# A change to a kernel

A Trainium2 kernel in raw Bass. Each change is traced through the code before it is run; then its result is given, and at the end why.

## The reference

~~~python
import numpy as np
import jax
import jax.numpy as jnp
def _softmax(x, axis=-1):
    return jax.nn.softmax(x, axis=axis)
def _gelu(x):
    return jax.nn.gelu(x, approximate=True)
def _silu(x):
    return jax.nn.silu(x)
def _sigmoid(x):
    return jax.nn.sigmoid(x)
def _layernorm(x, axis=-1, eps=1e-05):
    m = jnp.mean(x, axis=axis, keepdims=True)
    v = jnp.var(x, axis=axis, keepdims=True)
    return (x - m) / jnp.sqrt(v + eps)
def _scatter_add(tgt, idx, src, axis=0):
    return tgt.at[idx].add(src)
def _segment_sum(src, seg, n):
    return jax.ops.segment_sum(src, seg, n)
kernel_name = 'mk_adaln_d1_jaxref_r4_6dfda8'
def setup_inputs(seed: int=0):
    np.random.seed(seed)
    _w = jnp.asarray
    def _L0_attn_setup():
        import jax, jax.numpy as jnp
        import numpy as np
        N_HEADS = 16
        EMBED = 256
        HEAD = EMBED // N_HEADS
        key = jax.random.key(seed)
        k1, k2, k3, k4, k5 = jax.random.split(key, 5)
        x = jax.random.normal(k1, (2, 512, EMBED), dtype=jnp.float32)
        s_in = 1.0 / np.sqrt(EMBED)
        W_qkv = jax.random.uniform(k2, (3 * EMBED, EMBED), minval=-s_in, maxval=s_in, dtype=jnp.float32)
        b_qkv = jax.random.uniform(k3, (3 * EMBED,), minval=-s_in, maxval=s_in, dtype=jnp.float32)
        W_out = jax.random.uniform(k4, (EMBED, EMBED), minval=-s_in, maxval=s_in, dtype=jnp.float32)
        b_out = jax.random.uniform(k5, (EMBED,), minval=-s_in, maxval=s_in, dtype=jnp.float32)
        return {'x': x, 'W_qkv': W_qkv, 'b_qkv': b_qkv, 'W_out': W_out, 'b_out': b_out}
    _L0_attn_in = _L0_attn_setup()
    def _L0_ffn_setup():
        import jax, jax.numpy as jnp
        import numpy as np
        B, S, D, H = (8, 256, 256, 1024)
        E, R = (3, 8)
        SCALING = 1.0 / R
        def _mole(x, W, b, A, Bm, Rw):
            gates = jax.nn.softmax(jnp.einsum('bsd,de->bse', x, Rw), axis=-1)
            base = jnp.einsum('bsd,dh->bsh', x, W) + b
            z = jnp.einsum('bsd,edr->ebsr', x, A)
            zg = z * jnp.transpose(gates, (2, 0, 1))[..., None]
            lora = jnp.einsum('ebsr,erh->bsh', zg, Bm)
            return base + SCALING * lora
        key = jax.random.key(seed)
        ks = jax.random.split(key, 12)
        s = lambda k, shape, scale: jax.random.normal(k, shape, dtype=jnp.float32) * scale
        return {'x': s(ks[0], (B, S, D), 1.0), 'W1': s(ks[1], (D, H), D ** (-0.5)), 'b1': jnp.zeros((H,), jnp.float32), 'A1': s(ks[2], (E, D, R), D ** (-0.5)), 'B1': s(ks[3], (E, R, H), 0.0) + s(ks[4], (E, R, H), R ** (-0.5)), 'R1': s(ks[5], (D, E), D ** (-0.5)), 'W2': s(ks[6], (H, D), H ** (-0.5)), 'b2': jnp.zeros((D,), jnp.float32), 'A2': s(ks[7], (E, H, R), H ** (-0.5)), 'B2': s(ks[8], (E, R, D), R ** (-0.5)), 'R2': s(ks[9], (H, E), H ** (-0.5))}
    _L0_ffn_in = _L0_ffn_setup()
    _L0_c = _w((lambda *s: np.random.randn(*s).astype(np.float32) * 0.05)(2, 256))
    _L0_wmod = _w((lambda *s: np.random.randn(*s).astype(np.float32) * 0.05)(256, 6 * 256) * 256 ** (-0.5))
    _d = {'L0_attn_x': _L0_attn_in['x'], 'L0_attn_W_qkv': _L0_attn_in['W_qkv'], 'L0_attn_b_qkv': _L0_attn_in['b_qkv'], 'L0_attn_W_out': _L0_attn_in['W_out'], 'L0_attn_b_out': _L0_attn_in['b_out'], 'L0_ffn_W1': _L0_ffn_in['W1'], 'L0_ffn_b1': _L0_ffn_in['b1'], 'L0_ffn_A1': _L0_ffn_in['A1'], 'L0_ffn_B1': _L0_ffn_in['B1'], 'L0_ffn_R1': _L0_ffn_in['R1'], 'L0_ffn_W2': _L0_ffn_in['W2'], 'L0_ffn_b2': _L0_ffn_in['b2'], 'L0_ffn_A2': _L0_ffn_in['A2'], 'L0_ffn_B2': _L0_ffn_in['B2'], 'L0_ffn_R2': _L0_ffn_in['R2'], 'L0_c': _L0_c, 'L0_wmod': _L0_wmod}
    _x0 = _d['L0_attn_x']
    _d['L0_attn_x'] = jax.random.normal(jax.random.fold_in(jax.random.key(seed), 1), (2, 2048, 256), dtype=_x0.dtype)
    del _x0
    return _d
def reference(L0_attn_x, L0_attn_W_qkv, L0_attn_b_qkv, L0_attn_W_out, L0_attn_b_out, L0_ffn_W1, L0_ffn_b1, L0_ffn_A1, L0_ffn_B1, L0_ffn_R1, L0_ffn_W2, L0_ffn_b2, L0_ffn_A2, L0_ffn_B2, L0_ffn_R2, L0_c, L0_wmod):
    def _L0_attn_ref(x, W_qkv, b_qkv, W_out, b_out):
        import jax, jax.numpy as jnp
        import numpy as np
        N_HEADS = 16
        EMBED = 256
        HEAD = EMBED // N_HEADS
        n, seq_len, _ = x.shape
        qkv = x @ W_qkv.T + b_qkv
        q, k, v = jnp.split(qkv, 3, axis=2)
        def heads(t):
            return t.reshape(n, seq_len, N_HEADS, HEAD).transpose(0, 2, 1, 3)
        q, k, v = (heads(q), heads(k), heads(v))
        logits = jnp.einsum('bhqd,bhkd->bhqk', q, k) / jnp.sqrt(jnp.float32(HEAD))
        causal = jnp.tril(jnp.ones((seq_len, seq_len), dtype=bool))
        logits = jnp.where(causal[None, None], logits, -jnp.inf)
        attn = jax.nn.softmax(logits, axis=-1)
        o = jnp.einsum('bhqk,bhkd->bhqd', attn, v)
        o = o.transpose(0, 2, 1, 3).reshape(n, seq_len, EMBED)
        return o @ W_out.T + b_out
    def _L0_ffn_ref(x, W1, b1, A1, B1, R1, W2, b2, A2, B2, R2):
        import jax, jax.numpy as jnp
        import numpy as np
        B, S, D, H = (8, 256, 256, 1024)
        E, R = (3, 8)
        SCALING = 1.0 / R
        def _mole(x, W, b, A, Bm, Rw):
            gates = jax.nn.softmax(jnp.einsum('bsd,de->bse', x, Rw), axis=-1)
            base = jnp.einsum('bsd,dh->bsh', x, W) + b
            z = jnp.einsum('bsd,edr->ebsr', x, A)
            zg = z * jnp.transpose(gates, (2, 0, 1))[..., None]
            lora = jnp.einsum('ebsr,erh->bsh', zg, Bm)
            return base + SCALING * lora
        h = _mole(x, W1, b1, A1, B1, R1)
        h = jax.nn.relu(h)
        return _mole(h, W2, b2, A2, B2, R2)
    x = L0_attn_x
    mod = (_silu(L0_c) @ L0_wmod).reshape(L0_c.shape[0], 6, 1, -1)
    sa, ca, ga, sb, cb, gb = (mod[:, 0], mod[:, 1], mod[:, 2], mod[:, 3], mod[:, 4], mod[:, 5])
    ga = (2 * (ga >= 0) - 1) * jnp.maximum(jnp.abs(ga), 0.25)
    gb = (2 * (gb >= 0) - 1) * jnp.maximum(jnp.abs(gb), 0.25)
    h = _layernorm(x, axis=-1) * (1 + ca) + sa
    x = x + ga * _L0_attn_ref(h, L0_attn_W_qkv, L0_attn_b_qkv, L0_attn_W_out, L0_attn_b_out)
    h = _layernorm(x, axis=-1) * (1 + cb) + sb
    x = x + gb * _L0_ffn_ref(h, L0_ffn_W1, L0_ffn_b1, L0_ffn_A1, L0_ffn_B1, L0_ffn_R1, L0_ffn_W2, L0_ffn_b2, L0_ffn_A2, L0_ffn_B2, L0_ffn_R2)
    return x
_drawn_inputs = setup_inputs
def setup_inputs(seed=0):
    import zlib
    import numpy as np
    out = dict(_drawn_inputs(seed))
    spreads = {'L0_ffn_b1': (0.0, 0.469), 'L0_ffn_b2': (0.0, 1.518)}
    factors = {'L0_attn_W_qkv': 8.0,
     'L0_attn_b_qkv': 8.0,
     'L0_attn_W_out': 6.946,
     'L0_attn_b_out': 27.97,
     'L0_ffn_A1': 3.677,
     'L0_ffn_B1': 3.716,
     'L0_ffn_R1': 7.047,
     'L0_ffn_A2': 3.802,
     'L0_ffn_B2': 3.921,
     'L0_ffn_R2': 6.618}
    for name, (base, spread) in spreads.items():
        noise = np.random.default_rng([zlib.crc32(name.encode()), seed]).standard_normal(out[name].shape)
        drawn = base * np.exp(spread * noise) if base else spread * noise
        out[name] = jnp.asarray(drawn.astype(out[name].dtype))
    for name, factor in factors.items():
        out[name] = (out[name] * factor).astype(out[name].dtype)
    return out
~~~

## The kernel

This version passes the check below. Parts that the changes do not touch are left out, as marked.

~~~python
import collections
from contextlib import ExitStack
import concourse.bass as bass
from concourse import mybir
P = 128
F32 = mybir.dt.float32
F32R = mybir.dt.float32r
BF16 = mybir.dt.bfloat16
ALU = mybir.AluOpType
ACT = mybir.ActivationFunctionType
AX = mybir.AxisListType.X
B, S, D = 2, 2048, 256
# ... lines 13 to 22 left out
NEG = -3.0e38
BLK = 512
NJ = S // BLK
NCHUNK = B * NJ
GH = 4
NG = NH // GH
UNITS = [(0, J, g) for J in range(NJ - 1) for g in range(NG)]
UNITS += [unit for g in range(NG) for unit in ((0, NJ - 1, g), (1, 0, g))]
UNITS += [(1, J, g) for J in range(1, NJ) for g in range(NG)]
NU = len(UNITS)
FIRST = [sum(4 * (J + 1) for _, J, _ in UNITS[:u]) for u in range(NU + 1)]
NSTEP = FIRST[-1]
LAST_UNIT = [max(u for u, (b, J, _) in enumerate(UNITS) if NJ * b + J == c) for c in range(NCHUNK)]
DONE = [FIRST[u + 1] for u in LAST_UNIT]
STEP = [(u, t) for u, (_, J, _) in enumerate(UNITS) for t in range(4 * (J + 1))]
TB = 256
TT = TB // P
NBLK = T // TB
ROWS = 3 * HD
ST_ROWS = ROWS + 2
K_BUFS, Q_BUFS, V_BUFS, P_BUFS, FX_BUFS = 7, 3, 6, 3, 3
PV_LAG = 2
MAX_LEAD = 3
LOAD_LEAD = 3
A_SLOTS, M_BANK, M_BANKS, O_BANK = 2, 4, 3, 7
S_START = [-26, -22, -15, -7, 10, 20, 48, 56, 64, 74, 112, 126, 172, 180, 212, 226]
F_START = [28, 48, 64, 84, 122, 146, 186, 198, 210, 222, 234, 246, 268, 282, 327, 328]
D_START = [done + (5 if done < NSTEP else 3) for done in DONE]
S_CHAIN = [("s_load", 0), ("s_stat", 1), ("s_xhat", 1), ("s_turn", 1), ("s_qk0", 2), ("s_qk1", 1), ("s_v", 1),
           ("s_store", 2)]
# ... lines 53 to 63 left out
def place():
    when, taken = {}, set()
    for chain, starts in ((S_CHAIN, S_START), (D_CHAIN, D_START), (F_CHAIN, F_START)):
        for n, start in enumerate(starts):
# ... lines 68 to 80 left out
BEGIN, END = min(S_START) - 1, max(WHEN.values()) + 3
# ... lines 82 to 88 left out
def unit_pairs(u):
    J = UNITS[u][1]
    full = [(c, i, slice(p, p + 1), BLK, False) for c in range(J) for i in range(4) for p in range(2)]
    diagonal = []
    for r in range(4):
        together = 2 if r < 2 else 1
        diagonal += [(J, r, slice(p, p + together), (r + 1) * P, True) for p in range(0, 2, together)]
    return full + diagonal
PAIRS = [unit_pairs(u) for u in range(NU)]
K_BLOCKS = [(u, c) for u, (_, J, _) in enumerate(UNITS) for c in range(J + 1)]
K_SLOT = {block: kb % K_BUFS for kb, block in enumerate(K_BLOCKS)}
K_ROUND = {block: kb // K_BUFS for kb, block in enumerate(K_BLOCKS)}
# ... lines 101 to 107 left out
def pair_steps():
    at = {s: [] for s in range(BEGIN - 1, END)}
    todo = []
    for u, (b, J, _) in enumerate(UNITS):
        for k, pair in enumerate(PAIRS[u]):
            free = [stored(b, J), stored(b, pair[0]), keys_free(K_BLOCKS.index((u, pair[0]))) + 2]
            free += [FIRST[u - Q_BUFS + 1] + 2] if u >= Q_BUFS else []
# ... lines 115 to 117 left out
    for s in range(begin, NSTEP):
        due, rate = 0, 0.0
        for n, (_, end, _, _) in enumerate(todo):
# ... lines 121 to 135 left out
def groups(s):
    pairs = PAIRS_AT[s]
    half = (len(pairs) + 1) // 2
    return pairs[:half], pairs[half:]
def maxima_banks():
    at, used, last = {}, [0] * M_BANKS, M_BANKS - 1
    def take(name):
        nonlocal last
        last = (last + 1) % M_BANKS
# ... lines 145 to 158 left out
def key_loads():
    at = {s: [] for s in range(BEGIN - 1, END)}
    for kb, (u, c) in enumerate(K_BLOCKS):
        need = min(STEP_OF_PAIR[u, k] for k, pair in enumerate(PAIRS[u]) if pair[0] == c)
        step = max(need - LOAD_LEAD, keys_free(kb))
        b, J, _ = UNITS[u]
# ... lines 165 to 168 left out
def query_loads():
    at = {s: [] for s in range(BEGIN - 1, END)}
    for u in range(NU):
        need = STEP_OF_PAIR[u, 0]
        step = max(need - LOAD_LEAD, FIRST[u - Q_BUFS + 1] if u >= Q_BUFS else BEGIN)
        b, J, _ = UNITS[u]
        assert WHEN["s_store", 2 * (NJ * b + J) + 1] < step < need, (u, step, need)
# ... lines 176 to 178 left out
def build_program(nc, x, cT, wmod, wqkvT, bqkv, bv, woutT, bout, w1, b1, ar1, bl1, w2, b2, ar2, bl2, out):
    q_rows = nc.dram_tensor("q_rows", [B, NH, ROWS, S], F32, kind="Internal").ap()
    k_rows = nc.dram_tensor("k_rows", [B, NH, ROWS, S], F32, kind="Internal").ap()
    o_rows = nc.dram_tensor("o_rows", [NCHUNK, NH, 32, BLK], F32, kind="Internal").ap()
    r_rows = nc.dram_tensor("r_rows", [NCHUNK, NH, BLK], F32, kind="Internal").ap()
    with ExitStack() as whole:
        def sb(ctx, name, shape, dt=F32):
            return ctx.enter_context(nc.sbuf_tensor(name, shape, dt))
        def sem(name):
            return whole.enter_context(nc.semaphore(name))
        def sems(name, count):
            return [sem(f"{name}{q}") for q in range(count)]
        def pair_of(ctx, name, shape):
            return tuple(sb(ctx, f"{name}_{x}", shape, F32R) for x in ("hi", "lo"))
        ps = whole.enter_context(nc.psum_tensor("ps", [P, 8, BLK], F32))
        w1_p = pair_of(whole, "w1", [P, KC, FF])
        w2_p = pair_of(whole, "w2", [P, FC, D + ZP])
        wout_p = pair_of(whole, "wout", [P, KC, D])
        wqkv_p = pair_of(whole, "wqkv", [P, KC, 3 * D])
        ar1_p = pair_of(whole, "ar1", [P, KC, ZP])
        bl1_s = sb(whole, "bl1_s", [LR, FF], F32R)
        bl2_s = sb(whole, "bl2_s", [LR, D], F32R)
        bq_sb = sb(whole, "bq_sb", [P, 2 * KC])
        bv_sb = sb(whole, "bv_sb", [P, D])
        gates = sb(whole, "gates", [P, 2, B, D])
        boutg = sb(whole, "boutg", [P, B, D])
        b2g = sb(whole, "b2g", [P, B, D])
        mod = sb(whole, "mod", [P, B, 4, KC])
        ident = sb(whole, "ident", [P, P])
        pick = sb(whole, "pick", [P, 3, P], BF16)
        mask_k = sb(whole, "mask_k", [P, 3, P], BF16)
        mask_q = sb(whole, "mask_q", [P, 3, P], BF16)
        mhalf = sb(whole, "mhalf", [P, TT])
        kst = sb(whole, "kst", [P, K_BUFS, 2, BLK], F32R)
        prob = sb(whole, "prob", [P, P_BUFS, GH, BLK])
        sx = sb(whole, "sx", [P, 2, TT, D])
        raw = prob[:].rearrange("p n h x -> p (n h x)")
        w1_full = raw[:, 0:KC * FF].rearrange("p (k n) -> p k n", k=KC)
        w2_full = raw[:, KC * FF:KC * FF + FC * (D + ZP)].rearrange("p (k n) -> p k n", k=FC)
        x_in = x.rearrange("(n t p) d -> n p t d", t=TT, p=P)
        out_rows = out.rearrange("(n t p) d -> n p t d", t=TT, p=P)
        c_in, wmod_in, wqkv_in, rows_in, ffn_in = (
            sem(n) for n in ("c_in", "wmod_in", "wqkv_in", "rows_in", "ffn_in"))
        zeroed, highs, cols_done, rows_done = (sem(n) for n in ("zeroed", "highs", "cols_done", "rows_done"))
        exp_c, dve0, pool0, tables, scaled = (sem(n) for n in ("exp_c", "dve0", "pool0", "tables", "scaled"))
        sx_in = sems("sx_in", 2)
        with ExitStack() as tmp, nc.Block() as block:
# ... lines 226 to 230 left out
            zeros = sb(tmp, "zeros", [P, P])
# ... lines 232 to 246 left out
            def _(sp):
                sp.dma_start(c_sb[:], cT.rearrange("(k p) b -> p k b", p=P)).then_inc(c_in, 16)
                sp.dma_start(wmod_sb[:], wmod.rearrange("(k p) n -> p k n", p=P)).then_inc(wmod_in, 16)
                sp.dma_start(wqkv_sb[:], wqkvT.rearrange("(k p) n -> p k n", p=P)).then_inc(wqkv_in, 16)
                for n in range(2):
                    sp.dma_start(sx[:, n], x_in[n]).then_inc(sx_in[n], 16)
                sp.wait_ge(zeroed, 4)
                for dst, src in row_loads:
                    sp.dma_start(dst, src).then_inc(rows_in, 16)
                for dst, src in ((w1_full, w1), (w2_full[:, :, 0:D], w2), (w2_full[:, :, D:D + ZC], ar2)):
                    sp.dma_start(dst, src.rearrange("(k p) n -> p k n", p=P)).then_inc(ffn_in, 16)
            @block.gpsimd
            def _(pool):
                pool.memset(ones[:], 1.0).then_inc(pool0, 1)
                pool.memset(zeros[:], 0.0).then_inc(pool0, 1)
                pool.memset(mhalf[:], -0.5).then_inc(tables, 1)
                pool.wait_ge(pool0, 2)
                pool.affine_select(out=ident[:], in_=ones[:], compare_op=ALU.is_equal, fill=0.0, base=0,
                                   pattern=[[-1, P]], channel_multiplier=1).then_inc(tables, 1)
                for w in range(3):
                    off = 64 * (w - 1)
                    pool.affine_select(out=pick[:, w], in_=ones[:], compare_op=ALU.is_equal, fill=0.0, base=off,
                                       pattern=[[-1, P]], channel_multiplier=1).then_inc(tables, 1)
                    pool.affine_select(out=mask_k[:, w], in_=zeros[:], compare_op=ALU.is_ge, fill=NEG, base=-off,
                                       pattern=[[1, P]], channel_multiplier=-1).then_inc(tables, 1)
                    pool.affine_select(out=mask_q[:, w], in_=zeros[:], compare_op=ALU.is_ge, fill=NEG, base=off,
                                       pattern=[[-1, P]], channel_multiplier=1).then_inc(tables, 1)
                for a in range(2):
                    pool.wait_ge(tables, 11 + a)
                    pool.memset(kst[64 * a + 32:64 * a + 64].rearrange("p n h x -> p (n h x)").bitcast(F32), 1.0).then_inc(tables, 1)
            @block.scalar
            def _(act):
                act.wait_ge(c_in, 16)
                act.activation(ec[:], c_sb[:], ACT.Exp, scale=-1.0).then_inc(exp_c, 1)
                act.wait_ge(scaled, 1)
                act.copy(wqkv_p[0][:], wqkv_sb[:]).then_inc(highs, 1)
                act.wait_ge(rows_in, 16 * len(row_loads))
                act.copy(wout_p[0][:], wout_sb[:]).then_inc(highs, 1)
                act.copy(ar1_p[0][:], ar1_sb[:]).then_inc(highs, 1)
                for full, stack in ((bl1_sb, bl1_s), (bl2_sb, bl2_s)):
                    act.copy(stack[:], full[:]).then_inc(highs, 1)
            @block.tensor
            def _(pe):
                pe.wait_ge(dve0, 3)
                pe.wait_ge(wmod_in, 16)
                for v, i in enumerate((1, 0, 4, 3)):
                    for m in range(KC):
                        for k in range(KC):
                            col = i * D + m * P
                            last = pe.matmul(ps[:, 0, (v * KC + m) * B:(v * KC + m + 1) * B],
# ... lines 297 to 300 left out
                for v, i in enumerate((2, 5)):
                    for b in range(B):
                        for k in range(KC):
                            last = pe.matmul(ps[:, 1 + v, b * D:(b + 1) * D], silu_wide[:, k, b, :],
# ... lines 305 to 308 left out
            def _(dve):
# ... lines 310 to 330 left out
                cols = ps[:, 0, 0:4 * KC * B].rearrange("p (v m b) -> p v m b", v=4, m=KC)
# ... lines 332 to 338 left out
                for n, (full, (hi, lo)) in enumerate(splits[1:]):
                    dve.wait_ge(highs, n + 2)
                    link(dve.tensor_tensor(lo[:], full[:], hi[:].bitcast(F32), ALU.subtract))
                for n, (full, stack) in enumerate(((bl1_sb, bl1_s), (bl2_sb, bl2_s))):
                    dve.wait_ge(highs, len(splits) + n + 1)
                    low = slice(32, 32 + ER + 1)
                    link(dve.tensor_tensor(stack[low], full[low], stack[low].bitcast(F32), ALU.subtract))
                dve.wait_ge(rows_done, 1)
                for v in range(2):
                    link(dve.tensor_copy(gates[:, v].rearrange("p b d -> p (b d)"), ps[:, 1 + v, :]))
        PASSES = ((0, 0), (0, 1), (1, 0))
        QK_DMAS, FO_DMAS = 2 * 3 * KC, 2 * KC
        qst = sb(whole, "qst", [P, Q_BUFS, 2, BLK], F32R)
        vw = sb(whole, "vw", [P, V_BUFS, BLK // P, NH, HD + 1])
# ... lines 353 to 356 left out
        o_sb = sb(whole, "o_sb", [P, BLK])
        den = sb(whole, "den", [P, BLK * NH // P])
# ... lines 359 to 374 left out
        yg = sb(whole, "yg", [P, TT, D])
        f_stats = sb(whole, "f_stats", [P, TT, 6])
        f_mv = sb(whole, "f_mv", [P, TT, 2])
        f_root = sb(whole, "f_root", [P, 4, TT])
        fz = sb(whole, "fz", [P, 2, TT, ZP])
        gmax = sb(whole, "gmax", [P, 2, TT])
        gexp = sb(whole, "gexp", [P, 2, TT, E])
        gsum = sb(whole, "gsum", [P, 2, TT])
        zf = sb(whole, "zf", [P, 2, TT, ER])
        zg = sb(whole, "zg", [P, 2, TT, LR])
        zgT = [sb(whole, f"zgT{v}", [LR, TB], F32R) for v in range(2)]
        a_full, a_free = sem("a_full"), sem("a_free")
        m_full, m_free = sems("m_full", M_BANKS), sems("m_free", M_BANKS)
        k_in, q_in, m_in = sems("k_in", K_BUFS), sems("q_in", Q_BUFS), sems("m_in", Q_BUFS)
        pv_done, o_out, o_stored = sem("pv_done"), sem("o_out"), sem("o_stored")
        m_parts, o_zero, v_ones = sem("m_parts"), sem("o_zero"), sem("v_ones")
        dve_c, pool_c, w_high, split_done, gated, zg_zero, s_rooted, f_rooted = (
            sem(n) for n in ("dve_c", "pool_c", "w_high", "split_done", "gated", "zg_zero", "s_rooted", "f_rooted"))
        svar_done, sxhat_done, shT_done, qk_done = (
            sem(n) for n in ("svar_done", "sxhat_done", "shT_done", "qk_done"))
        qk_stored = sems("qk_stored", EARLY + 1)
        d_in, d_done, d_stored = sem("d_in"), sem("d_done"), sem("d_stored")
        fo_in, oT_done, x1_done, var_done, xhat_done, hT_done, hid_done, y_top, y_done = (
            sem(n) for n in ("fo_in", "oT_done", "x1_done", "var_done", "xhat_done", "hT_done",
                             "hid_done", "y_top", "y_done"))
        fx_in, y_stored = sems("fx_in", FX_BUFS), sems("y_stored", FX_BUFS)
        g_sub, g_exp, g_zg = sems("g_sub", 2), sems("g_exp", 2), sems("g_zg", 2)
        def counted(eng, chain):
# ... lines 403 to 417 left out
        with nc.Block() as block:
            @block.sync
            def _(sp):
                def chunk_stored(c):
                    for n in (2 * c, 2 * c + 1) if 2 * c < EARLY else (2 * c + 1,):
                        sp.wait_ge(*block_stored(n))
                def load_keys(kb):
                    u, c = K_BLOCKS[kb]
                    b, J, g = UNITS[u]
                    if kb >= K_BUFS:
                        u0, c0 = K_BLOCKS[kb - K_BUFS]
                        sp.wait_ge(a_full, 2 * (FIRST[u0] + 4 * c0 + 4))
                    chunk_stored(NJ * b + c)
                    for a in range(2):
                        src = k_rows[b, g * GH + a:(g + 1) * GH:2, :, c * BLK:(c + 1) * BLK]
                        sp.dma_start(kst[64 * a:64 * a + ROWS, kb % K_BUFS].bitcast(F32),
                                     src.rearrange("h r t -> r h t")).then_inc(k_in[kb % K_BUFS], 16)
                def load_queries(u):
                    b, J, g = UNITS[u]
                    if u >= Q_BUFS:
                        sp.wait_ge(a_full, 2 * FIRST[u - Q_BUFS + 1])
                    chunk_stored(NJ * b + J)
                    for a in range(2):
                        src = q_rows[b, g * GH + a:(g + 1) * GH:2, :, J * BLK:(J + 1) * BLK]
                        sp.dma_start(qst[64 * a:64 * a + ROWS, u % Q_BUFS].bitcast(F32),
                                     src.rearrange("h r t -> r h t")).then_inc(q_in[u % Q_BUFS], 16)
                def load_maxima(u):
                    bank, turn = M_AT["turn", u]
                    sp.wait_ge(m_free[bank], turn + 1)
                    for a in range(2):
                        sp.dma_start(qst[64 * a + ROWS:64 * a + ST_ROWS, u % Q_BUFS].bitcast(F32),
                                     mT[16 * a:16 * a + 16, u % 2, :]).then_inc(m_in[u % Q_BUFS], 16)
                def store_values(u):
                    b, J, g = UNITS[u]
                    sp.wait_ge(o_out, u + 1)
                    sp.dma_start(o_rows[NJ * b + J, g * GH:(g + 1) * GH].rearrange("h r t -> (h r) t"),
                                 o_sb[:]).then_inc(o_stored, 16)
                def s_load(n):
                    if n >= 2:
                        sp.wait_ge(shT_done, n - 1)
                        sp.dma_start(sx[:, n % 2], x_in[n]).then_inc(sx_in[n % 2], 16)
                def s_store(n):
                    b, t0 = batch(n), n * TB % S
                    full, hi = s_buffer(n)
                    for w, (rows, lows) in enumerate(((q_rows, (0, 0, 1)), (k_rows, (0, 1, 0)))):
                        sp.wait_ge(qk_done, 2 * n + w + 1)
                        for slot, low in enumerate(lows):
                            for c in range(KC):
                                m = KC * w + c
                                src = full[:, m] if low else hi[:, m].bitcast(F32)
                                sp.dma_start(rows[b, 8 * c:8 * c + 8, slot * HD:(slot + 1) * HD, t0:t0 + TB],
                                             src).then_inc(qk_stored[min(n, EARLY)], 16)
                def d_load(c):
                    sp.wait_ge(o_stored, 16 * (LAST_UNIT[c] + 1))
                    if c:
                        sp.wait_ge(d_stored, 16 * c)
                    sp.dma_start(den[:], o_rows[c, :, HD, :].rearrange("h (k x) -> h k x", k=P // NH)
                                 ).then_inc(d_in, 16)
                def d_store(c):
                    sp.wait_ge(d_done, c + 1)
                    sp.dma_start(r_rows[c].rearrange("h (k x) -> (h k) x", k=P // NH), den[:]).then_inc(d_stored, 16)
                def f_load(n):
                    c, cols = n // 2, slice(n % 2 * TB, n % 2 * TB + TB)
                    sp.wait_ge(d_stored, 16 * (c + 1))
                    if n:
                        sp.wait_ge(oT_done, n)
                        sp.wait_ge(x1_done, n)
                    for k in range(KC):
                        sp.dma_start(fo[:, k, :], o_rows[c, 8 * k:8 * k + 8, 0:HD, cols]).then_inc(fo_in, 16)
                        sp.dma_start(fd[:, k, :], r_rows[c, 8 * k:8 * k + 8, cols].unsqueeze(1)
                                     .broadcast_to((8, HD, TB))).then_inc(fo_in, 16)
                    if n == 0:
                        sp.wait_ge(*block_stored(1))
                        sp.wait_ge(*block_stored(3))
                    if n >= FX_BUFS:
                        sp.wait_ge(y_stored[n % FX_BUFS], 16 * (n // FX_BUFS))
                    sp.dma_start(fx[:, n % FX_BUFS], x_in[n]).then_inc(fx_in[n % FX_BUFS], 16)
                def f_out(n):
                    sp.wait_ge(y_done, n + 1)
                    sp.dma_start(out_rows[n], fx[:, n % FX_BUFS]).then_inc(y_stored[n % FX_BUFS], 16)
                pieces = {"s_load": s_load, "s_store": s_store, "d_load": d_load, "d_store": d_store,
                          "f_load": f_load, "f_out": f_out}
                sp.wait_ge(tables, 13)
                for s in range(BEGIN, END):
                    for u in Q_LOADS_AT[s]:
                        load_queries(u)
                    for kb in K_LOADS_AT[s]:
                        load_keys(kb)
                    if s - 2 in FIRST[1:]:
                        store_values(FIRST.index(s - 2) - 1)
                    if s in TURN_AT:
                        load_maxima(TURN_AT[s])
                    for piece, n in JOBS[s]:
                        if piece in pieces:
                            pieces[piece](n)
                for q in range(FX_BUFS):
                    sp.wait_ge(y_stored[q], 16 * len(range(q, NBLK, FX_BUFS)))
            @block.tensor
            def _(pe):
                def logits(s, p):
                    u, t = STEP[s]
                    J = UNITS[u][1]
                    skip = max(0, t - 4 * J) * P
                    width = BLK - skip
                    event = 2 * s + p
                    banks = [event % A_SLOTS * 2 + a for a in range(2)]
                    if t == 0 and p == 0:
                        pe.wait_ge(m_in[u % Q_BUFS], 32 * (u // Q_BUFS + 1))
                    if event >= A_SLOTS:
                        pe.wait_ge(a_free, event - A_SLOTS + 1)
                    slot = K_SLOT[u, t // 4]
                    for a in range(2):
                        half = slice(64 * a, 64 * a + ST_ROWS)
                        last = pe.matmul(ps[:, banks[a], 0:width], kst[half, slot, p, t % 4 * P:(t % 4 + 1) * P],
                                         qst[half, u % Q_BUFS, p, skip:BLK], start=True, stop=(t < 4 * J))
                    if t >= 4 * J:
                        for w, a in ((0, 0), (0, 1), (1, 0), (1, 1)):
                            half = slice(64 * a, 64 * a + 64)
                            last = pe.matmul(ps[:, banks[a], 0:P], pick[half, w - a + 1], mask_k[half, w - a + 1],
                                             start=False, stop=(w == 1))
                    last.then_inc(a_full, 1)
                def maximum(u, k):
                    J = UNITS[u][1]
                    c, i, both, width, diagonal = PAIRS[u][k]
                    if k == 0:
                        pe.wait_ge(q_in[u % Q_BUFS], 32 * (u // Q_BUFS + 1))
                    if k == 0 or PAIRS[u][k - 1][0] != c:
                        pe.wait_ge(k_in[K_SLOT[u, c]], 32 * (K_ROUND[u, c] + 1))
                    banks = []
                    for a in range(2):
                        bank, turn = M_AT["max", u, k, a]
                        if turn:
                            pe.wait_ge(m_free[bank], turn)
                        banks.append(bank)
                    final = both.stop - 1
                    for p in range(both.start, both.stop):
                        at = (p - both.start) * width
                        for a in range(2):
                            half = slice(64 * a, 64 * a + ROWS)
                            last = pe.matmul(ps[:, M_BANK + banks[a], at:at + width],
                                             qst[half, u % Q_BUFS, p, i * P:(i + 1) * P],
                                             kst[half, K_SLOT[u, c], p, 0:width], start=True, stop=not diagonal)
                            if not diagonal:
                                last.then_inc(m_full[banks[a]], 1)
                        if diagonal:
                            for w, a in ((0, 0), (0, 1), (1, 0), (1, 1)):
                                half = slice(64 * a, 64 * a + 64)
                                last = pe.matmul(ps[:, M_BANK + banks[a], at + width - P:at + width],
                                                 pick[half, w - a + 1], mask_q[half, w - a + 1],
                                                 start=False, stop=(w == 1))
                                if w == 1 and p == final:
                                    last.then_inc(m_full[banks[a]], 1)
                def turn_maxima(u):
                    bank, turn = M_AT["turn", u]
                    if turn:
                        pe.wait_ge(m_free[bank], turn)
                    pe.wait_ge(m_parts, u + 1)
                    pe.transpose(ps[0:32, M_BANK + bank, 0:P], mparts[:].rearrange("p a n x -> p (a n x)"),
                                 ident[:]).then_inc(m_full[bank], 1)
                def values(s):
                    u, t = STEP[s]
                    b, J, g = UNITS[u]
                    skip = max(0, t - 4 * J) * P
                    pe.wait_ge(a_free, 2 * (s + 1))
                    if s == 0:
                        pe.wait_ge(o_zero, 1)
                        pe.wait_ge(v_ones, 1)
                    if t == 0:
                        if u:
                            pe.wait_ge(o_out, u)
                        for n in (2 * (NJ * b + J), 2 * (NJ * b + J) + 1):
                            bank, turn = M_AT["s_v", n]
                            pe.wait_ge(m_free[bank], turn + 1)
                    for h in range(GH):
                        last = pe.matmul(ps[32 * h:32 * h + HD + 1, O_BANK, skip:BLK],
                                         vw[:, (NJ * b + t // 4) % V_BUFS, t % 4, g * GH + h, :],
                                         prob[:, s % P_BUFS, h, 0:BLK - skip],
                                         start=(t == 0), stop=(t == 4 * J + 3), tile_position=(0, 32 * h))
                    last.then_inc(pv_done, 1)
                def product(out, lhs, rhs, chunks, stop=True):
                    for k in range(chunks):
                        for n, (i, j) in enumerate(PASSES):
# ... lines 600 to 607 left out
                def turned(bank, src):
                    for k in range(KC):
                        for t in range(TT):
                            last = pe.transpose(ps[:, bank, k * TB + t * P:k * TB + (t + 1) * P],
# ... lines 612 to 617 left out
                def s_qk(n, w):
                    pe.wait_ge(shT_done, n + 1)
                    bank, full = job_bank(f"s_qk{w}", n)
                    for c in range(2):
                        m = 2 * w + c
                        last = product(ps[:, bank, c * TB:(c + 1) * TB],
# ... lines 624 to 626 left out
                def s_v(n):
                    bank, full = job_bank("s_v", n)
                    for t in range(TT):
                        last = product(ps[:, bank, t * D:(t + 1) * D], lambda i, k: shT[i][:, k, t * P:(t + 1) * P],
                                       lambda j, k: wqkv_p[j][:, k, 2 * D:], KC)
                    last.then_inc(full, 1)
                def f_proj(n):
                    pe.wait_ge(oT_done, n + 1)
                    bank, full = job_bank("f_proj", n)
                    for t in range(TT):
                        last = product(ps[:, bank, t * D:(t + 1) * D], lambda i, k: oT[i][:, k, t * P:(t + 1) * P],
# ... lines 638 to 643 left out
                def f_route(n):
                    pe.wait_ge(hT_done, n + 1)
                    bank, full = job_bank("f_route", n)
                    for t in range(TT):
                        last = product(ps[:, bank, t * 32:t * 32 + ZP], lambda i, k: fhT[i][:, k, t * P:(t + 1) * P],
                                       lambda j, k: ar1_p[j][:, k, :], KC)
                    last.then_inc(full, 1)
                def f_zturn(n, v):
                    pe.wait_ge(g_zg[v], n + 1)
                    bank, full = job_bank(("f_zturn", "f_zturn2")[v], n)
                    for t in range(TT):
                        last = pe.transpose(ps[0:LR, bank, t * P:(t + 1) * P], zg[:, v, t, :], ident[:])
                    last.then_inc(full, 1)
                def f_hid(n, j):
# ... lines 658 to 661 left out
                    for m in (2 * j, 2 * j + 1):
                        at = ps[:, bank, m % 2 * TB:(m % 2 + 1) * TB]
# ... lines 664 to 668 left out
                def f_down(n, t):
                    pe.wait_ge(hid_done, 4 * (n + 1))
                    bank, full = job_bank(f"f_down{t}", n)
                    for e, (i, j, m) in enumerate(DOWN):
                        last = pe.matmul(ps[:, bank, 0:D + ZP], hid[i][:, m, t * P:(t + 1) * P],
                                         w2_p[j][:, m, :], start=(e == 0), stop=(e == len(DOWN) - 1))
                    last.then_inc(full, 1)
                def f_low(n):
                    bank, turn = M_AT["f_zturn2", n]
                    pe.wait_ge(m_free[bank], turn + 1)
                    bank, full = job_bank("f_low", n)
                    for t in range(TT):
                        last = pe.matmul(ps[:, bank, t * D:(t + 1) * D], zgT[1][:, t * P:(t + 1) * P], bl2_s[:],
                                         start=True, stop=True)
                    last.then_inc(full, 1)
                pieces = {
                    "s_turn": s_turn, "s_qk0": lambda n: s_qk(n, 0), "s_qk1": lambda n: s_qk(n, 1), "s_v": s_v,
                    "f_proj": f_proj, "f_turn": f_turn, "f_route": f_route, "f_zturn": lambda n: f_zturn(n, 0),
                    "f_hid0": lambda n: f_hid(n, 0), "f_hid1": lambda n: f_hid(n, 1),
                    "f_hid2": lambda n: f_hid(n, 2), "f_hid3": lambda n: f_hid(n, 3),
                    "f_down0": lambda n: f_down(n, 0), "f_down1": lambda n: f_down(n, 1),
                    "f_zturn2": lambda n: f_zturn(n, 1), "f_low": f_low}
                pe.wait_ge(tables, 13)
                for s in range(BEGIN, END):
                    first, second = groups(s)
                    if 0 <= s < NSTEP:
                        logits(s, 0)
                    if s in TURN_AT:
                        turn_maxima(TURN_AT[s])
                    for u, k in first:
                        maximum(u, k)
                    if 0 <= s < NSTEP:
                        logits(s, 1)
                    if 0 <= s - PV_LAG < NSTEP:
                        values(s - PV_LAG)
                    for u, k in second:
                        maximum(u, k)
                    for piece, n in JOBS[s]:
                        if piece in pieces:
                            pieces[piece](n)
            @block.scalar
            def _(act):
                def exponential(s, p):
                    u, t = STEP[s]
                    width = BLK - max(0, t - 4 * UNITS[u][1]) * P
                    event = 2 * s + p
                    bank = event % A_SLOTS * 2
                    if s == 0 and p == 0:
                        act.wait_ge(split_done, 2)
                    if s >= P_BUFS and p == 0:
                        act.wait_ge(pv_done, s - P_BUFS + 1)
                    act.wait_ge(a_full, event + 1)
                    act.activation(prob[:, s % P_BUFS, 2 * p:2 * p + 2, 0:width], ps[:, bank:bank + 2, 0:width],
                                   ACT.Exp).then_inc(a_free, 1)
                def copy_out(u):
# ... lines 724 to 726 left out
                    act.copy(o_sb[:], ps[:, O_BANK, :]).then_inc(o_out, 1)
# ... lines 728 to 743 left out
                def modulate(bank, free, full, high, b, v):
                    for k in range(KC):
                        for dst in (full, high):
                            last = act.activation(dst[:, k, :], ps[:, bank, k * TB:(k + 1) * TB], ACT.Identity,
# ... lines 748 to 757 left out
                def s_qk(n, w):
# ... lines 759 to 762 left out
                    for c in range(2):
                        for dst in (full, hi):
                            last = act.activation(dst[:, 2 * w + c, :], ps[:, bank, c * TB:(c + 1) * TB], ACT.Identity,
# ... lines 766 to 780 left out
                def f_zturn(n, v):
# ... lines 782 to 784 left out
                    act.copy(zgT[v][:], ps[0:LR, bank, 0:TB]).then_inc(free, 1)
                def f_hid(n, j):
# ... lines 787 to 794 left out
                    act.activation(hidf[:].rearrange("p m t -> p (m t)"), ps[:, bank, :], ACT.Relu)
                    act.activation(hid[0][:, 2 * j:2 * j + 2].rearrange("p m t -> p (m t)"), ps[:, bank, :],
# ... lines 797 to 804 left out
                for s in range(BEGIN, END):
# ... lines 806 to 808 left out
                    if 0 <= s < NSTEP:
# ... lines 810 to 819 left out
            def _(dve):
                link = counted(dve, dve_c)
                def bound_gates():
                    sign, size = (t[:].rearrange("p t d -> p (t d)") for t in (fxh, yg))
                    for v in range(2):
                        gate = gates[:, v].rearrange("p b d -> p (b d)")
                        link(dve.tensor_scalar(sign, gate, 0.0, 2.0, ALU.is_ge, ALU.mult))
# ... lines 827 to 831 left out
                    for v, out_g in enumerate((boutg, b2g)):
                        dve.tensor_tensor(out_g[:], out_g[:], gates[:, v], ALU.mult).then_inc(gated, 1)
                def maximum(u, k):
                    J = UNITS[u][1]
                    c, i, both, width, _ = PAIRS[u][k]
                    for a in range(2):
# ... lines 838 to 840 left out
                        dve.tensor_reduce(mx[:, u % 2, a, both, i, c],
                                          ps[:, M_BANK + bank, 0:n * width].rearrange("p (h x) -> p h x", h=n),
                                          AX, ALU.max).then_inc(m_free[bank], 1)
                def make_parts(u):
                    J = UNITS[u][1]
# ... lines 846 to 852 left out
                    link(dve.tensor_reduce(negm[:], mx[:, u % 2, :, :, :, 0:J + 1].rearrange("p a h i c -> p (a h i) c"),
# ... lines 854 to 858 left out
                def copy_parts(u):
                    bank, turn = M_AT["turn", u]
                    dve.wait_ge(m_full[bank], turn + 1)
                    if u >= 2:
                        dve.wait_ge(m_in[(u - 2) % Q_BUFS], 32 * ((u - 2) // Q_BUFS + 1))
                    dve.tensor_copy(mT[:, u % 2, :].bitcast(F32R),
                                    ps[0:32, M_BANK + bank, 0:P]).then_inc(m_free[bank], 1)
# ... lines 866 to 873 left out
                def low_weights():
                    for v, (full, (hi, lo)) in enumerate(((w1_full, w1_p), (w2_full, w2_p))):
# ... lines 876 to 893 left out
                def s_v(n):
# ... lines 895 to 898 left out
                    dve.tensor_tensor(vw[:, c % V_BUFS, n % 2 * TT:(n % 2 + 1) * TT, :, 0:HD],
                                      ps[:, bank, :].rearrange("p (t h d) -> p t h d", t=TT, h=NH),
# ... lines 901 to 907 left out
                def f_proj(n):
                    bank, free = job_full("f_proj", n)
                    dve.wait_ge(oT_done, n + 1)
                    dve.tensor_tensor(fd[:], ps[:, bank, :].rearrange("p (t d) -> p t d", t=TT),
# ... lines 912 to 930 left out
                def f_route(n):
# ... lines 932 to 934 left out
                    dve.tensor_copy(fz[:, 0], ps[:, bank, 0:TT * 32].rearrange("p (t c) -> p t c", c=32)
# ... lines 936 to 954 left out
                def f_down(n, t):
# ... lines 956 to 959 left out
                    link(dve.tensor_copy(fz[:, 1, t], ps[:, bank, D:D + ZP]), wait=False)
                    dve.tensor_tensor(yg[:, t], ps[:, bank, 0:D], gates[:, 1, batch(n)],
# ... lines 962 to 965 left out
                def f_low(n):
                    dve.wait_ge(y_top, 2 * (n + 1))
                    bank, free = job_full("f_low", n)
                    dve.tensor_tensor(yg[:], ps[:, bank, :].rearrange("p (t d) -> p t d", t=TT),
# ... lines 970 to 977 left out
                dve.memset(ps[:, O_BANK, :], 0.0).then_inc(o_zero, 1)
# ... lines 979 to 1001 left out
            def _(pool):
# ... lines 1003 to 1026 left out
                def s_qk(n, w):
                    half = slice(2 * w, 2 * w + 2)
                    full, hi = s_buffer(n)
                    job_left(f"s_qk{w}", n)
                    pool.tensor_tensor(full[:, half], full[:, half], hi[:, half].bitcast(F32),
# ... lines 1032 to 1063 left out
                    job_left(f"f_down{t}", n)
                    pool.tensor_tensor(fx[:, n % FX_BUFS, t], fx[:, n % FX_BUFS, t], yg[:, t],
                                       ALU.add).then_inc(y_top, 1)
                def f_low(n):
                    job_left("f_low", n)
                    pool.wait_ge(y_top, 2 * (n + 1))
                    pool.tensor_tensor(fx[:, n % FX_BUFS], fx[:, n % FX_BUFS], yg[:], ALU.add).then_inc(y_done, 1)
                drains = {
                    "s_turn": s_turn, "s_qk0": lambda n: s_qk(n, 0), "s_qk1": lambda n: s_qk(n, 1),
                    "f_proj": f_proj, "f_turn": f_turn,
                    "f_hid0": lambda n: f_hid(n, 0), "f_hid1": lambda n: f_hid(n, 1),
                    "f_hid2": lambda n: f_hid(n, 2), "f_hid3": lambda n: f_hid(n, 3),
                    "f_down0": lambda n: f_down(n, 0), "f_down1": lambda n: f_down(n, 1), "f_low": f_low}
                pieces = {"s_stat": s_stat, "f_norm": f_norm, "f_stat": f_stat, "f_base": f_base}
                pool.memset(vw[:, :, :, :, HD:].rearrange("p n t h o -> p (n t h) o"), 1.0).then_inc(v_ones, 1)
                for s in range(BEGIN, END):
                    for piece, n in JOBS[s - 1]:
                        if piece in drains:
                            drains[piece](n)
                    for piece, n in JOBS[s]:
                        if piece in pieces:
                            pieces[piece](n)
_NAMES = ["x", "cT", "wmod", "wqkvT", "bqkv", "bv", "woutT", "bout", "w1", "b1", "ar1", "bl1", "w2", "b2",
          "ar2", "bl2"]
def kernel(**inputs):
    import numpy as np
    import concourse.bacc as bacc
    from concourse.bass_utils import run_bass_kernel_spmd
    a = {k.removeprefix("L0_"): np.asarray(v) for k, v in inputs.items()}
    laid = {
# ... lines 1094 to 1112 left out
~~~

## The check

Each version is built for the chip and then run in the instruction-level simulator with its race detector on. The run must end, and the outputs must be finite and agree with the reference within bounds. A version can fail by a data race, a semaphore race, a deadlock, NaN or inf, wrong values, a read of memory that it has not written, or a refusal by the build. The simulator fills memory that was never written with NaN and refuses most reads of bytes that still belong to an earlier tile. The race detector takes semaphore waits and drains, with what follows from them, as order. Queue order serves between TensorE's matmuls and transposes, except in the row-tile case below; on another engine it does not order a compute instruction's write after an earlier compute instruction's read, whatever the distance. It also counts as data races, when nothing orders them, two engines on one PSUM bank and 32-partition quadrant, reads included; two matmuls from different row tiles of one tiling mode into one bank and quadrant; and two Pool instructions in which different Q7 cores both read or both write the same 16 partitions, the cores being counted from each operand's start partition. A wait on an engine's compute instruction covers its earlier compute instructions. Most reads of SBUF or PSUM bytes last written under another tensor's name are refused, padding included.

## Change 1, to the kernel above

~~~diff
--- before.py
+++ after.py
@@ -35,6 +35,7 @@
 LAST_UNIT = [max(u for u, (b, J, _) in enumerate(UNITS) if NJ * b + J == c) for c in range(NCHUNK)]
 DONE = [FIRST[u + 1] for u in LAST_UNIT]
 STEP = [(u, t) for u, (_, J, _) in enumerate(UNITS) for t in range(4 * (J + 1))]
+DIAGONAL = {s: n for n, s in enumerate(s for s, (u, t) in enumerate(STEP) if t >= 4 * UNITS[u][1])}
 TB = 256
 TT = TB // P
 NBLK = T // TB
@@ -206,7 +207,6 @@
         mod = sb(whole, "mod", [P, B, 4, KC])
         ident = sb(whole, "ident", [P, P])
         pick = sb(whole, "pick", [P, 3, P], BF16)
-        mask_k = sb(whole, "mask_k", [P, 3, P], BF16)
         mask_q = sb(whole, "mask_q", [P, 3, P], BF16)
         mhalf = sb(whole, "mhalf", [P, TT])
         kst = sb(whole, "kst", [P, K_BUFS, 2, BLK], F32R)
@@ -267,12 +267,10 @@
                     off = 64 * (w - 1)
                     pool.affine_select(out=pick[:, w], in_=ones[:], compare_op=ALU.is_equal, fill=0.0, base=off,
                                        pattern=[[-1, P]], channel_multiplier=1).then_inc(tables, 1)
-                    pool.affine_select(out=mask_k[:, w], in_=zeros[:], compare_op=ALU.is_ge, fill=NEG, base=-off,
-                                       pattern=[[1, P]], channel_multiplier=-1).then_inc(tables, 1)
                     pool.affine_select(out=mask_q[:, w], in_=zeros[:], compare_op=ALU.is_ge, fill=NEG, base=off,
                                        pattern=[[-1, P]], channel_multiplier=1).then_inc(tables, 1)
                 for a in range(2):
-                    pool.wait_ge(tables, 11 + a)
+                    pool.wait_ge(tables, 8 + a)
                     pool.memset(kst[64 * a + 32:64 * a + 64].rearrange("p n h x -> p (n h x)").bitcast(F32), 1.0).then_inc(tables, 1)
             @block.scalar
             def _(act):
@@ -386,6 +384,7 @@
         a_full, a_free = sem("a_full"), sem("a_free")
         m_full, m_free = sems("m_full", M_BANKS), sems("m_free", M_BANKS)
         k_in, q_in, m_in = sems("k_in", K_BUFS), sems("q_in", Q_BUFS), sems("m_in", Q_BUFS)
+        masked = sem("masked")
         pv_done, o_out, o_stored = sem("pv_done"), sem("o_out"), sem("o_stored")
         m_parts, o_zero, v_ones = sem("m_parts"), sem("o_zero"), sem("v_ones")
         dve_c, pool_c, w_high, split_done, gated, zg_zero, s_rooted, f_rooted = (
@@ -497,7 +496,7 @@
                     sp.dma_start(out_rows[n], fx[:, n % FX_BUFS]).then_inc(y_stored[n % FX_BUFS], 16)
                 pieces = {"s_load": s_load, "s_store": s_store, "d_load": d_load, "d_store": d_store,
                           "f_load": f_load, "f_out": f_out}
-                sp.wait_ge(tables, 13)
+                sp.wait_ge(tables, 10)
                 for s in range(BEGIN, END):
                     for u in Q_LOADS_AT[s]:
                         load_queries(u)
@@ -529,12 +528,7 @@
                     for a in range(2):
                         half = slice(64 * a, 64 * a + ST_ROWS)
                         last = pe.matmul(ps[:, banks[a], 0:width], kst[half, slot, p, t % 4 * P:(t % 4 + 1) * P],
-                                         qst[half, u % Q_BUFS, p, skip:BLK], start=True, stop=(t < 4 * J))
-                    if t >= 4 * J:
-                        for w, a in ((0, 0), (0, 1), (1, 0), (1, 1)):
-                            half = slice(64 * a, 64 * a + 64)
-                            last = pe.matmul(ps[:, banks[a], 0:P], pick[half, w - a + 1], mask_k[half, w - a + 1],
-                                             start=False, stop=(w == 1))
+                                         qst[half, u % Q_BUFS, p, skip:BLK], start=True, stop=True)
                     last.then_inc(a_full, 1)
                 def maximum(u, k):
                     J = UNITS[u][1]
@@ -578,7 +572,10 @@
                     u, t = STEP[s]
                     b, J, g = UNITS[u]
                     skip = max(0, t - 4 * J) * P
-                    pe.wait_ge(a_free, 2 * (s + 1))
+                    if t >= 4 * J:
+                        pe.wait_ge(masked, DIAGONAL[s] + 1)
+                    else:
+                        pe.wait_ge(a_free, 2 * (s + 1))
                     if s == 0:
                         pe.wait_ge(o_zero, 1)
                         pe.wait_ge(v_ones, 1)
@@ -688,7 +685,7 @@
                     "f_hid2": lambda n: f_hid(n, 2), "f_hid3": lambda n: f_hid(n, 3),
                     "f_down0": lambda n: f_down(n, 0), "f_down1": lambda n: f_down(n, 1),
                     "f_zturn2": lambda n: f_zturn(n, 1), "f_low": f_low}
-                pe.wait_ge(tables, 13)
+                pe.wait_ge(tables, 10)
                 for s in range(BEGIN, END):
                     first, second = groups(s)
                     if 0 <= s < NSTEP:
@@ -1075,8 +1072,15 @@
                     "f_hid2": lambda n: f_hid(n, 2), "f_hid3": lambda n: f_hid(n, 3),
                     "f_down0": lambda n: f_down(n, 0), "f_down1": lambda n: f_down(n, 1), "f_low": f_low}
                 pieces = {"s_stat": s_stat, "f_norm": f_norm, "f_stat": f_stat, "f_base": f_base}
+                def hide_later_keys(s):
+                    pool.wait_ge(a_free, 2 * (s + 1))
+                    corner = prob[:, s % P_BUFS, :, 0:P]
+                    pool.affine_select(out=corner, in_=corner, compare_op=ALU.is_ge, fill=0.0, base=0,
+                                       pattern=[[0, GH], [1, P]], channel_multiplier=-1).then_inc(masked, 1)
                 pool.memset(vw[:, :, :, :, HD:].rearrange("p n t h o -> p (n t h) o"), 1.0).then_inc(v_ones, 1)
                 for s in range(BEGIN, END):
+                    if s - 1 in DIAGONAL:
+                        hide_later_keys(s - 1)
                     for piece, n in JOBS[s - 1]:
                         if piece in drains:
                             drains[piece](n)
~~~

### Trace

1. Hunks, in order.
- `DIAGONAL`: maps each step `s` with `t >= 4 * J` to its ordinal.
- `mask_k` (bf16 `[P, 3, P]`) is no longer allocated, and its three `affine_select` writes go.
- `tables`: the Pool waits become `8 + a`; the SP and PE waits go from 13 to 10.
- New semaphore `masked`.
- `logits`: the four mask matmuls on a diagonal tile go; `stop=True` always.
- `values`: diagonal steps wait on `masked`, others still on `a_free`.
- Pool: `hide_later_keys(s)` zeroes part of `prob[:, s % 3, :, 0:P]` in place after the exponential, called at loop `s + 1`.

2. Count of `tables`. The increments are `mhalf` 1, `ident` 1, and two per `w` for three `w`: 8. The two `kst` memsets wait for 8 and 9 and bring it to 10. SP and PE wait for 10, which is the final value. Any other wait on `tables`, in DVE's left-out lines for instance, is not printed. The visible counts agree.

3. Names. `mask_k` is read only in the removed matmuls among the printed lines. `zeros` is still read for `mask_q`, and `pick` is still read in `maximum`. A smaller SBUF total cannot cause a refusal.

4. Is the cleared triangle the right one? The `logits` output has keys on partitions (stationary `kst`, 128 keys) and queries on columns from `skip`. For J=0, t=0, `skip` is 0, so column x is query x and partition p is key p. For t=2, `skip` is 256, so column 0 is query 256, and partition 0 is key 256. For t=3 the width is 128, so the corner is the whole tile. The select keeps `x - p >= 0`, that is, query at or after key. `[[0, GH], [1, P]]` repeats this over four heads, matching `[P, 4, 128]`. Keys later than the query receive 0.0, and the ones column of `vw` gives a denominator from the same masked `prob`.

5. Legality of the select. `prob` is SBUF fp32, starts at partition 0 and covers 128 partitions; Pool touches no PSUM here. Each Q7 core keeps its own 16 partitions, and nearby Pool instructions also start at partition 0 in the printed lines. No conflict between cores appears from this access.

6. Is `prob` ordered? `exponential(s, 0)` and `(s, 1)` increment `a_free` to `2s + 1` and `2s + 2`. Pool waits for `2 * (s + 1)`, so both writes have landed. PE's `values(s)` waits for `masked >= DIAGONAL[s] + 1`. For s=0..3 of unit (0, 0, 0) the ordinals are 0..3 and the waits 1..4, met by exactly those selects. The wait on `masked` carries the `a_free` order through Pool. Slot reuse: `exponential(s + 3, 0)` waits for `pv_done >= s + 1`, after `values(s)`, hence after the select. The last step, NSTEP-1, is masked at Pool loop NSTEP and read by PE at NSTEP+1, both below END because D_CHAIN starts at NSTEP + 3. The overlay of `raw` on `prob` is guarded by `split_done` before the first exponential, and Pool follows that exponential.

7. Removed order. The `a_free` wait in `values` is the only wait taken away for diagonal steps. `logits` has its own `a_free, event - A_SLOTS + 1`, so the reuse of logits banks does not lean on it. The first matmul into each bank has `start=True` and now always `stop=True`, so dropping the accumulation into it leaves no open group. The increment sits on the a=1 matmul; the a=0 matmul to the other bank is earlier in the TensorE queue, and the Trainium skill says matmuls complete in program order.

8. Does the new wait make a cycle? At PE loop s+2, `values(s)` needs Pool to reach the start of loop s+1. Before it Pool must finish drains of `JOBS[s-1]` and pieces of `JOBS[s]`. PE's part of these jobs is issued at loops s-1 and s, before it blocks. `exponential(s)` needs `pv_done` for step s-3 and `logits(s)`, both earlier in PE order. `logits(s + 2, 1)` needs `a_free` of step s+1, whose exponential needs `values(s - 2)`. The visible edges all point backwards; waits inside left-out Pool pieces cannot be followed.

9. Numerical range. Earlier, a later key's logit had NEG = -3.0e38 added before `ACT.Exp`, giving 0. Now `exponential` evaluates it unmasked. What is subtracted? The maxima still come from `maximum`, which adds `mask_q` with NEG, so `qst` carries the row maximum over allowed keys only. For query 0 that is the single logit of key 0. The argument for later key j is then logit(0, j) - logit(0, 0), which nothing bounds above.

10. How large can it be? `W_qkv` is uniform within 1/16, times 8: ±0.5, variance 1/12. A normalised row of 256 gives q and k components of variance 21.3, standard deviation 4.6. The product over 16 channels divided by 4 has a standard deviation near 21. fp32 exp overflows above about 88.7, near 4.2 such deviations. For row 0 the largest of 127 later keys sits near +2.6 deviations, so the overflow needs key 0 near -1.6 or lower, or a longer q. That is roughly 7 to 10 percent per head. With 2 batches and 16 heads about three rows of this kind are expected, and row 1 and the next few add more. At least one overflow is very likely. The Trainium skill describes high-range inputs of an activation going to a saturation cubic and does not give exp's overflow value; in fp32 the result is inf.

11. Does the inf reach the output? The select replaces rather than multiplies, so an inf at `x < p` becomes 0.0 before `values` reads it. The final output would then be right. But between `exponential` and `hide_later_keys` the tile `prob` really holds inf, written by the ACTIVATE and read by Pool. Inf that turns up on the way like this, written by an ACTIVATE and read by another instruction, counts as a failure. The earlier kernel avoided it by masking with a finite NEG ahead of the exp.

12. Weighing. Ordering, counts, triangle and slot reuse close on printed lines. The fault found is in the first steps: unit (0, 0, g), s=0 in each head group (and batch 1's first unit), where rows with few allowed keys have an unbounded exponent. It does not depend on the schedule. The doubt is whether an inf that is overwritten before use is caught, and whether the drawn values exceed 88.7. The forecast is that inf appears in `prob` at the exponential of a first-chunk diagonal tile.

Verdict before the run: it produces NaN or inf (chance of passing: 30 in 100).

### Result

The version produced NaN or inf.

~~~text
NonfiniteError: dt.float32@ps_set:[[4096, 128], [1, 1024]]_acted has 162 nonfinite elements, 0.12359619140625%
~~~

## Trying a fix

Steps 9 to 12 found this. The message's `_acted` value is the exponential's result; 1024 per partition is two banks at width 512, with `skip` 0. Its 162 nonfinite elements arise before Pool's select. Each diagonal argument must be bounded before `ACT.Exp`, on ScalarE, since Pool cannot reach PSUM.

~~~diff
--- before.py
+++ after.py
@@ -385,5 +385,5 @@
         m_full, m_free = sems("m_full", M_BANKS), sems("m_free", M_BANKS)
         k_in, q_in, m_in = sems("k_in", K_BUFS), sems("q_in", Q_BUFS), sems("m_in", Q_BUFS)
-        masked = sem("masked")
+        masked, clamped = sem("masked"), sem("clamped")
         pv_done, o_out, o_stored = sem("pv_done"), sem("o_out"), sem("o_stored")
         m_parts, o_zero, v_ones = sem("m_parts"), sem("o_zero"), sem("v_ones")
@@ -716,6 +716,11 @@
                         act.wait_ge(pv_done, s - P_BUFS + 1)
                     act.wait_ge(a_full, event + 1)
-                    act.activation(prob[:, s % P_BUFS, 2 * p:2 * p + 2, 0:width], ps[:, bank:bank + 2, 0:width],
-                                   ACT.Exp).then_inc(a_free, 1)
+                    weights = prob[:, s % P_BUFS, 2 * p:2 * p + 2, 0:width]
+                    if s in DIAGONAL:
+                        act.activation(weights, ps[:, bank:bank + 2, 0:width], ACT.Relu, scale=-1.0).then_inc(clamped, 1)
+                        act.wait_ge(clamped, 2 * DIAGONAL[s] + p + 1)
+                        act.activation(weights, weights, ACT.Exp, scale=-1.0).then_inc(a_free, 1)
+                    else:
+                        act.activation(weights, ps[:, bank:bank + 2, 0:width], ACT.Exp).then_inc(a_free, 1)
                 def copy_out(u):
                     act.wait_ge(pv_done, FIRST[u + 1])
~~~

`exp(-relu(-x))` equals `exp(min(x, 0))`, so no diagonal result exceeds 1. Allowed arguments lie at or below 0 apart from rounding, provided the left-out lines subtract the row maximum. `clamped` gains two per diagonal step, in event order, and orders the in-place read; `a_free` still follows the PSUM read. No SBUF is added. The remaining doubt is a deadlock or race in left-out lines that the inf hid. Chance of passing: 85 in 100.

The patched version passed the check.

The run confirms that clamping the argument cures the fault and that the order of `clamped` holds in the simulator; the version was not run on a chip. Pool's masking stays; a second ACTIVATE on each diagonal event is the price, and the clamp also covers columns past `P`. "Must be bounded ... on ScalarE, since Pool cannot reach PSUM" is too narrow: VectorE reads and writes PSUM too. The forecast's proviso about the subtracted maximum rests on left-out lines.

## Why change 1 failed

The rule, taken from the message, is that an ACTIVATE result must be finite, even where a later instruction overwrites it before use. Before the change, the matmuls with `mask_k` put a finite `NEG` on every later key ahead of `last.then_inc(a_full, 1)`, so `ACT.Exp` gave 0 there. On a chip `fill=0.0` would likely overwrite every such element before `values` reads it, so only the checker objects; this was not run.

The trace in hindsight. Steps 9 to 11 decided it: the subtracted maximum covers allowed keys, the exponent is unmasked, and the fill comes too late for the check.

Step 12 is false in "`s=0` in each head group": step 0 belongs to unit (0, 0, 0) alone, and the next three units begin at steps 4, 8 and 12.

Step 10's spread recounts: 256/12 = 21.3, and 4 × 21.3 / 4 = 21.3. Its row count was an estimate. Step 9 relies partly on `make_parts`, most of which is left out. Step 8 could not follow the left-out Pool pieces; the patched version keeps the select on Pool and its `masked` wait, and its run ended without a deadlock.

The first result settles both doubts of step 12: the drawn values do overflow, and an infinity due to be overwritten is still caught.

To carry over. When a causal mask moves from before the exponential to after it, check whether the subtracted row maximum covers the entries no longer masked. If it covers allowed keys only, the exponent is unbounded, and zeroing afterwards does not make the intermediate finite.
